# A change to a kernel

A Trainium2 kernel in raw Bass. Each change is traced through the code before it is run; then its result is given, and at the end why.

## The inputs

From the reference program:

~~~python
kernel_name = 'mk_dlrm_tower_d1_rec_r8_09a21f'
~~~

The reference program's inputs, by name, type and shape:

~~~text
dense_ctx: float32 [1024, 16]
ids: int32 [1024, 32]
tbl_0: float32 [1000, 64]
tbl_1: float32 [1000, 64]
tbl_2: float32 [12500, 64]
tbl_3: float32 [1250, 64]
tbl_4: float32 [125000, 64]
tbl_5: float32 [125000, 64]
tbl_6: float32 [1000, 64]
tbl_7: float32 [1250, 64]
tbl_8: float32 [125000, 64]
tbl_9: float32 [1000, 64]
tbl_10: float32 [12500, 64]
tbl_11: float32 [12500, 64]
tbl_12: float32 [1000, 64]
tbl_13: float32 [1250, 64]
tbl_14: float32 [1250, 64]
tbl_15: float32 [1250, 64]
tbl_16: float32 [12500, 64]
tbl_17: float32 [12500, 64]
tbl_18: float32 [1250, 64]
tbl_19: float32 [1000, 64]
tbl_20: float32 [1250, 64]
tbl_21: float32 [12500, 64]
tbl_22: float32 [12500, 64]
tbl_23: float32 [1000, 64]
tbl_24: float32 [1250, 64]
tbl_25: float32 [1250, 64]
tbl_26: float32 [12500, 64]
tbl_27: float32 [1000, 64]
tbl_28: float32 [1000, 64]
tbl_29: float32 [1000, 64]
tbl_30: float32 [1000, 64]
tbl_31: float32 [1000, 64]
W_top1: float32 [512, 512]
b_top1: float32 [512]
W_top2: float32 [512, 256]
b_top2: float32 [256]
W_top3: float32 [256, 1]
L0_rec_W: float32 [496, 64, 64]
~~~

## The kernel

This version passes the check below.

~~~python
from contextlib import ExitStack
import numpy as np
import concourse.bass as bass
from concourse import mybir
ALU = mybir.AluOpType
ACT = mybir.ActivationFunctionType
F32 = mybir.dt.float32
F32R = mybir.dt.float32r
P = 128
B = 1024
F = 32
D = 64
FP = F // 2
HB = 512
HALVES = B // HB
BT = HB // P
NPAIR = F * (F - 1) // 2
NCTX = 16
STEPS = FP * HALVES
UNITS = 2 * NPAIR // 4 + FP // 2
CHUNK = 64
CHUNKS = UNITS // CHUNK
H1, H2 = 512, 256
MLP_BANKS = H1 // P + H2 // P + 1
RING = 3
REDUCE_LAG = 2
REDUCE_BATCH = 3
PRODS = REDUCE_LAG + REDUCE_BATCH
RAW = 2
WSLOTS = 4
GATHERS = 4
X_RING = 4
X_SLOTS = 20
RESIDENT = 6
PIECE = 8
SOME_BY_POOL = (13,9)
ALL_BY_POOL = (13,9)
DVE_PIECES = 1
MLP_STEPS = (2,3,4)
SPREAD = 12
SOON = 1
APART = 4
LO0 = 3
LO1 = 4
G0 = 1
GSTEP = 1
GLEAD = 0
WPULL = 0
def first_pair(i):
    return sum(F - 1 - a for a in range(i))
def step_of(g):
    return g // FP, FP - 1 - g % FP
def resident(g):
    return g % FP < RESIDENT
def fields_to_split(g):
    h, m = step_of(g)
    return [i for i in (2 * m + 1, 2 * m) if i < F - 1 and not (h and resident(g))]
def pool_splits(piece):
    g, i, a, n = piece
    half, s = divmod(g, FP)
    if s >= ALL_BY_POOL[half]:
        return True
    return s >= SOME_BY_POOL[half] and a // PIECE >= DVE_PIECES
def pieces_of_field(i):
    pairs = F - 1 - i
    return [(a, min(PIECE, pairs - a)) for a in range(0, pairs, PIECE)]
def groups_of_step(m):
    return [m] + list(range(FP - 1, m, -1))
def row_fields():
    rows = []
    for g in range(FP):
        m = step_of(g)[1]
        for k in groups_of_step(m):
            if k == m:
                rows.append((NPAIR + m, first_pair(2 * m)))
            else:
                for i in (2 * m, 2 * m + 1):
                    a = first_pair(i) + 2 * k - i - 1
                    rows.append((a, a + 1))
    return rows
def z_row(u):
    return 32 * (u % 4) + 2 * (u % CHUNK // 4)
def w1_rows():
    index = np.zeros((P, CHUNKS), np.int32)
    for u, (a, b) in enumerate(row_fields()):
        index[z_row(u), u // CHUNK] = a
        index[z_row(u) + 1, u // CHUNK] = b
    return index
def make_plan():
    groups, pieces, prepare = [], [], []
    units = 0
    for g in range(STEPS):
        for k in groups_of_step(step_of(g)[1]):
            groups.append((g, k, units))
            units += 1 if k == step_of(g)[1] else 2
        mine = []
        for i in fields_to_split(g):
            for a, n in pieces_of_field(i):
                mine.append(("split_w", len(pieces)))
                pieces.append((g, i, a, n))
        prepare.append((mine, [("transpose", g), ("split_x", (g, 0)), ("split_x", (g, 1))]))
    first = [next(G for G, x in enumerate(groups) if x[0] == g) for g in range(STEPS)] + [len(groups)]
    before = [[] for _ in groups]
    rows = [(odd, t) for odd in (0, 1) for t in range(BT)]
    for g in range(STEPS):
        w, x = prepare[g]
        if g == 0:
            before[0] += [("gather", (a, *row)) for a in range(GATHERS + 1) for row in rows] + w + x
            continue
        begin, end = first[g - 1], first[g]
        if g > FP // 2:
            end -= 2
        if g <= FP:
            at = min(end, begin + SOON)
        else:
            at = min(end, max(first[g - X_RING + 1], end - SPREAD, at + APART))
        for n, piece in enumerate(w):
            spot = max(0, begin - WPULL + n * (end - begin) // len(w))
            before[spot].append(piece)
        before[at] += x[:1]
        if g + GATHERS < STEPS:
            for n, row in enumerate(rows):
                before[at + (GSTEP * n + G0 if g + GATHERS > FP + GLEAD else 0)].append(("gather", (g + GATHERS, *row)))
            if g + GATHERS == FP:
                before[at].append(("gather_w1", 0))
        before[min(end, at + LO0)] += x[1:2]
        before[min(end, at + LO1)] += x[2:]
    plan, done, diagonal = [("context", h) for h in range(HALVES)], 0, -1
    def reduce_up_to(n):
        nonlocal done
        while done < n:
            plan.append(("reduce", done))
            done += 1
    for G, (g, k, u) in enumerate(groups):
        h, m = step_of(g)
        if k == m:
            reduce_up_to(diagonal + 1)
            diagonal = G
            if h and g % FP in MLP_STEPS:
                reduce_up_to(first[FP])
                n = MLP_STEPS.index(g % FP) + 1
                plan += [("layer1_early", 0)] * (n == 1) + [(f"layer{n}", 0)]
        plan += before[G]
        plan.append(("project", G))
        if G + 1 - done >= REDUCE_LAG + REDUCE_BATCH:
            reduce_up_to(done + REDUCE_BATCH)
    plan.append(("layer1_early", HALVES - 1))
    reduce_up_to(len(groups))
    plan += [(f"layer{n}", HALVES - 1) for n in (1, 2, 3)]
    return plan, groups, pieces
def dlrm_tower(nc, dense_ctx, ids, tables, W, W1, b1, W2, b2, W3, w1_index, out):
    plan, groups, pieces = make_plan()
    last_of_chunk = {}
    for G, (g, k, u) in enumerate(groups):
        n = 1 if k == step_of(g)[1] else 2
        for x in range(u, u + n):
            if x % CHUNK == CHUNK - 1:
                last_of_chunk[G] = x // CHUNK
    ctx = ExitStack()
    with ctx:
        def sb(name, shape, dt=F32):
            return ctx.enter_context(nc.sbuf_tensor(name, shape, dt))
        def sem(name):
            return ctx.enter_context(nc.semaphore(name))
        ids_sb = sb("ids_sb", [P, HALVES * BT, F], mybir.dt.int32)
        w1_index_sb = sb("w1_index_sb", [P, CHUNKS], mybir.dt.int32)
        context_rows = sb("context_rows", [P, HALVES * BT, NCTX])
        gathered = sb("gathered", [P, GATHERS, BT, 2, D])
        raw_w = sb("raw_w", [D, RAW, F - 1, D])
        w_split = sb("w_split", [P, WSLOTS, F, D], F32R)
        w_resident = sb("w_resident", [P, 2 * RESIDENT ** 2, D], F32R)
        x_hi = sb("x_hi", [P, X_RING, 2, HB], F32R)
        x_lo = sb("x_lo", [P, X_RING, 2, HB], F32R)
        X = sb("X", [P, X_SLOTS, HB])
        products = sb("products", [P, PRODS, 2, HB])
        diagonal = sb("diagonal", [P, HALVES, HB])
        ident = sb("ident", [P, P])
        ones_window = sb("ones_window", [P, 62])
        diag_window = sb("diag_window", [P, FP, 62])
        z = sb("z", [P, CHUNKS, HB])
        h1 = sb("h1", [P, H1 // P, HB])
        h2 = sb("h2", [P, H2 // P, HB])
        w1_sb = sb("w1_sb", [P, CHUNKS, H1])
        w2_sb = sb("w2_sb", [P, H1 // P, H2])
        w3_sb = sb("w3_sb", [P, H2 // P])
        b1_sb = sb("b1_sb", [P, H1 // P])
        b2_sb = sb("b2_sb", [P, H2 // P])
        y = h1[0:1, 0, :]
        left = ctx.enter_context(nc.psum_tensor("left", [P, RING, 2, HB], F32))
        xT = ctx.enter_context(nc.psum_tensor("xT", [P, HB], F32))
        z_sum = ctx.enter_context(nc.psum_tensor("z_sum", [P, HB], F32))
        ids_loaded = sem("ids_loaded")
        index_loaded = sem("index_loaded")
        context_loaded = sem("context_loaded")
        w1_loaded = sem("w1_loaded")
        mlp_loaded = sem("mlp_loaded")
        raw_loaded = [sem(f"raw_loaded{r}") for r in range(RAW)]
        rows_gathered = [sem(f"rows_gathered{r}") for r in range(GATHERS)]
        constants_zeroed = sem("constants_zeroed")
        ident_ready = sem("ident_ready")
        windows_ready = sem("windows_ready")
        diagonal_zeroed = sem("diagonal_zeroed")
        split_zeroed = sem("split_zeroed")
        transposed = sem("transposed")
        context_placed = sem("context_placed")
        x_hi_natural = sem("x_hi_natural")
        x_copied = sem("x_copied")
        x_lo_natural = sem("x_lo_natural")
        x_hi_doubled = sem("x_hi_doubled")
        x_lo_doubled = sem("x_lo_doubled")
        w_hi_ready = sem("w_hi_ready")
        w_lo_by_dve = sem("w_lo_by_dve")
        w_lo_by_pool = sem("w_lo_by_pool")
        projected = sem("projected")
        multiplied = sem("multiplied")
        reduced = sem("reduced")
        z_copied = sem("z_copied")
        layer_summed = sem("layer_summed")
        layer_copied = sem("layer_copied")
        y_stored = sem("y_stored")
        slot, freed, use, mlp_banks = {}, [], 0, 0
        for what, n in plan:
            if what == "project":
                slot[what, n] = use
                freed.append((multiplied, n + 1))
                use += 1
            elif what in ("layer1_early", "layer2", "layer3"):
                for piece in range(2 if what == "layer1_early" else 1):
                    slot[what.removesuffix("_early"), n, piece] = use
                    mlp_banks += 1 if what == "layer3" else 2
                    freed.append((layer_copied, mlp_banks))
                    use += 1
        def claim(eng, n):
            if n >= RING:
                eng.wait_ge(*freed[n - RING])
            return n % RING
        def groups_through(g):
            return sum(1 for x in groups if x[0] <= g)
        diag_group = [next(G for G, x in enumerate(groups) if x[0] == g) for g in range(STEPS)]
        last_use = {}
        for G, (g, k, u) in enumerate(groups):
            last_use[step_of(g)[0], k] = G
        def units_through(G):
            g, k, u = groups[G]
            return u + (1 if k == step_of(g)[1] else 2)
        loads = [(g, i) for g in range(STEPS) for i in fields_to_split(g)]
        last_piece = {x[:2]: n for n, x in enumerate(pieces)}
        def weights(g, i, part, cell, n):
            s = g % FP
            if resident(g):
                at = 2 * (s * s + (s + 1) * (i % 2)) + cell
                return w_resident[part, at:at + n, :]
            return w_split[part, i % WSLOTS, cell:cell + n, :]
        def wait_w_lo(eng, n):
            by_pool = sum(pool_splits(x) for x in pieces[:n + 1])
            by_dve = n + 1 - by_pool
            if by_pool:
                eng.wait_ge(w_lo_by_pool, by_pool)
            if by_dve:
                eng.wait_ge(w_lo_by_dve, by_dve)
        def x_slot(h, k):
            return (FP * h + FP - 1 - k) % X_SLOTS
        block = ctx.enter_context(nc.Block())
        def split_w_lo(eng, n, made):
            g, i, a, pairs = pieces[n]
            load = loads.index((g, i))
            eng.wait_ge(w_hi_ready, n + 1)
            cell = a + 1 - i % 2
            eng.tensor_tensor(weights(g, i, slice(D, P), cell, pairs), raw_w[:, load % RAW, a:a + pairs, :],
                              weights(g, i, slice(0, D), cell, pairs).bitcast(F32), ALU.subtract).then_inc(made, 1)
        @block.sync
        def _(sp):
            sp.dma_start(ids_sb[:, :, :], ids.rearrange("(t p) f -> p t f", p=P)).then_inc(ids_loaded, 16)
            sp.dma_start(context_rows[:, :, :], dense_ctx.rearrange("(t p) f -> p t f", p=P)).then_inc(context_loaded, 16)
            sp.dma_start(w1_index_sb[:, :], w1_index).then_inc(index_loaded, 16)
            for n, (g, i) in enumerate(loads):
                if n >= RAW:
                    wait_w_lo(sp, last_piece[loads[n - RAW]])
                a, pairs = first_pair(i), F - 1 - i
                sp.dma_start(raw_w[:, n % RAW, 0:pairs, :],
                             W[a:a + pairs].rearrange("p d e -> d p e")).then_inc(raw_loaded[n % RAW], 16)
                if n == 6:
                    sp.dma_start(w2_sb[:, :, :], W2.rearrange("(c p) n -> p c n", p=P)).then_inc(mlp_loaded, 16)
                    with nc.allow_non_contiguous_dma(reason="a few hundred words"):
                        sp.dma_start(w3_sb[:, :], W3.rearrange("(c p) n -> p (c n)", p=P)).then_inc(mlp_loaded, 16)
                        sp.dma_start(b1_sb[:, :], b1.rearrange("(c p) -> p c", p=P)).then_inc(mlp_loaded, 16)
                        sp.dma_start(b2_sb[:, :], b2.rearrange("(c p) -> p c", p=P)).then_inc(mlp_loaded, 16)
            for h in range(HALVES):
                sp.wait_ge(layer_copied, MLP_BANKS * (h + 1))
                sp.dma_start(out[h * HB:(h + 1) * HB, :].rearrange("b o -> o b"), y).then_inc(y_stored, 16)
            sp.wait_ge(y_stored, 16 * HALVES)
        @block.gpsimd
        def _(pool):
            nc.gpsimd.memset(ident[:, :], 0.0).then_inc(constants_zeroed, 1)
            nc.gpsimd.memset(ones_window[:, :], 0.0).then_inc(constants_zeroed, 1)
            nc.gpsimd.memset(diag_window[:, :, :], 0.0).then_inc(constants_zeroed, 1)
            pool.wait_ge(constants_zeroed, 3)
            nc.gpsimd.affine_select(out=ident[:, :], in_=ident[:, :], compare_op=ALU.not_equal, fill=1.0, base=0,
                                    pattern=[[-1, P]], channel_multiplier=1).then_inc(ident_ready, 1)
            pool.wait_ge(ids_loaded, 16)
            def gather(g, odd, t):
                h, m = step_of(g)
                f = 2 * m + odd
                if g >= GATHERS and (odd, t) == (0, 0):
                    pool.wait_ge(transposed, HALVES + g - GATHERS + 1)
                pool.indirect_dma_start(
                    out=gathered[:, g % GATHERS, t, odd, :], out_offset=None, in_=tables[f],
                    in_offset=bass.IndirectOffsetOnAxis(ap=ids_sb[:, h * BT + t, f:f + 1], axis=0),
                ).then_inc(rows_gathered[g % GATHERS], 16)
            def gather_w1():
                pool.wait_ge(index_loaded, 16)
                for c in range(CHUNKS):
                    pool.indirect_dma_start(
                        out=w1_sb[:, c, :], out_offset=None, in_=W1,
                        in_offset=bass.IndirectOffsetOnAxis(ap=w1_index_sb[:, c:c + 1], axis=0),
                    ).then_inc(w1_loaded, 16)
            for what, n in plan:
                if what == "gather":
                    gather(*n)
                elif what == "gather_w1":
                    gather_w1()
                elif what == "split_w" and pool_splits(pieces[n]):
                    split_w_lo(pool, n, w_lo_by_pool)
        @block.vector
        def _(dve):
            nc.vector.memset(diagonal[:, :, :], 0.0).then_inc(diagonal_zeroed, 1)
            nc.vector.memset(w_split[:, 0:WSLOTS:2, 0, :].bitcast(F32), 0.0).then_inc(split_zeroed, 1)
            for g in range(RESIDENT):
                nc.vector.memset(weights(g, 2 * step_of(g)[1], slice(0, P), 0, 1).bitcast(F32), 0.0).then_inc(split_zeroed, 1)
            dve.wait_ge(constants_zeroed, 3)
            nc.vector.memset(ones_window[0:D, 30:31], 1.0).then_inc(windows_ready, 1)
            nc.vector.memset(ones_window[D:P, 31:32], 1.0).then_inc(windows_ready, 1)
            nc.vector.memset(diag_window[D:P, :, 31:32], 1.0).then_inc(windows_ready, 1)
            dve.wait_ge(ident_ready, 1)
            nc.vector.tensor_copy(diag_window[0:NCTX, :, 30], ident[0:NCTX, 0:FP]).then_inc(windows_ready, 1)
            def split_x(g, odd):
                dve.wait_ge(x_hi_natural, 2 * (g + 1))
                dve.wait_ge(x_copied, g + 1)
                h, m = step_of(g)
                if g >= X_RING:
                    dve.wait_ge(projected, groups_through(g - X_RING))
                at = slice(D * odd, D * odd + D)
                nc.vector.tensor_tensor(x_lo[at, g % X_RING, odd, :], X[at, x_slot(h, m), :],
                                        x_hi[at, g % X_RING, odd, :].bitcast(F32), ALU.subtract).then_inc(x_lo_natural, 1)
            def multiply(G):
                g, k, u = groups[G]
                h, m = step_of(g)
                s = slot["project", G] % RING
                dve.wait_ge(projected, G + 1)
                if k == m:
                    if g % FP == 0:
                        dve.wait_ge(context_placed, h + 1)
                    else:
                        dve.wait_ge(reduced, units_through(diag_group[g - 1]))
                    nc.vector.tensor_tensor(diagonal[D:P, h, :], left[D:P, s, 0, :], X[D:P, x_slot(h, k), :],
                                            ALU.mult).then_inc(multiplied, 1)
                    return
                if G >= PRODS:
                    dve.wait_ge(reduced, units_through(G - PRODS))
                nc.vector.tensor_tensor(products[:, G % PRODS, :, :], left[:, s, :, :],
                                        X[:, x_slot(h, k):x_slot(h, k) + 1, :].to_broadcast([P, 2, HB]), ALU.mult).then_inc(multiplied, 1)
            for what, n in plan:
                if what == "split_x":
                    split_x(*n)
                elif what == "split_w" and not pool_splits(pieces[n]):
                    split_w_lo(dve, n, w_lo_by_dve)
                elif what == "project":
                    multiply(n)
        @block.scalar
        def _(act):
            def place_context(h):
                act.wait_ge(transposed, h + 1)
                act.wait_ge(diagonal_zeroed, 1)
                nc.scalar.activation(diagonal[0:NCTX, h, :], xT[0:NCTX, :], ACT.Copy).then_inc(context_placed, 1)
            def read_transposed(g):
                h, m = step_of(g)
                act.wait_ge(transposed, HALVES + g + 1)
                if g >= X_RING:
                    act.wait_ge(projected, groups_through(g - X_RING))
                for odd in (0, 1):
                    at = slice(D * odd, D * odd + D)
                    nc.scalar.activation(x_hi[at, g % X_RING, odd, :], xT[at, :], ACT.Copy).then_inc(x_hi_natural, 1)
                if g >= X_SLOTS:
                    act.wait_ge(multiplied, last_use[step_of(g - X_SLOTS)] + 1)
                nc.scalar.activation(X[:, x_slot(h, m), :], xT[:, :], ACT.Copy).then_inc(x_copied, 1)
                for odd in (0, 1):
                    at, other = slice(D * odd, D * odd + D), slice(D - D * odd, P - D * odd)
                    nc.scalar.activation(x_hi[other, g % X_RING, odd, :], xT[at, :], ACT.Copy).then_inc(x_hi_doubled, 1)
            def double_lo(g, odd):
                act.wait_ge(x_lo_natural, 2 * g + odd + 1)
                at, other = slice(D * odd, D * odd + D), slice(D - D * odd, P - D * odd)
                nc.scalar.activation(x_lo[other, g % X_RING, odd, :], x_lo[at, g % X_RING, odd, :].bitcast(F32),
                                     ACT.Copy).then_inc(x_lo_doubled, 1)
            def round_w(n):
                g, i, a, pairs = pieces[n]
                load = loads.index((g, i))
                act.wait_ge(raw_loaded[load % RAW], 16 * (load // RAW + 1))
                if g >= 2:
                    act.wait_ge(projected, groups_through(g - 2))
                nc.scalar.activation(weights(g, i, slice(0, D), a + 1 - i % 2, pairs),
                                     raw_w[:, load % RAW, a:a + pairs, :], ACT.Copy).then_inc(w_hi_ready, 1)
            def copy_z(G):
                c = last_of_chunk[G]
                act.wait_ge(reduced, CHUNK * (c + 1))
                if c >= CHUNKS:
                    act.wait_ge(layer_summed, MLP_BANKS * (c // CHUNKS - 1) + H1 // P)
                nc.scalar.activation(z[:, c % CHUNKS, :], z_sum[:, :], ACT.Copy).then_inc(z_copied, 1)
            def relu(what, h, piece):
                s = slot[what, h, piece] % RING
                n = MLP_BANKS * h + {"layer1": 0, "layer2": H1 // P}[what] + 2 * piece
                act.wait_ge(mlp_loaded, 64)
                if what == "layer1" and h:
                    act.wait_ge(y_stored, 16 * h)
                for j in (0, 1):
                    c = 2 * piece + j
                    to, bias = (h1, b1_sb) if what == "layer1" else (h2, b2_sb)
                    act.wait_ge(layer_summed, n + j + 1)
                    nc.scalar.activation(to[:, c, :], left[:, s, j, :], ACT.Relu,
                                         bias=bias[:, c:c + 1]).then_inc(layer_copied, 1)
            for what, n in plan:
                if what == "context":
                    place_context(n)
                elif what == "transpose":
                    read_transposed(n)
                elif what == "split_x":
                    double_lo(*n)
                elif what == "split_w":
                    round_w(n)
                elif what == "reduce" and n in last_of_chunk:
                    copy_z(n)
                elif what in ("layer1", "layer2"):
                    for piece in range(2 if what == "layer1" else 1):
                        relu(what, n, piece)
                elif what == "layer3":
                    act.wait_ge(layer_summed, MLP_BANKS * (n + 1))
                    nc.scalar.activation(y, left[0:1, slot[what, n, 0] % RING, 0, :],
                                         ACT.Copy).then_inc(layer_copied, 1)
        @block.tensor
        def _(pe):
            def transpose_context(h):
                if h == 0:
                    pe.wait_ge(ident_ready, 1)
                    pe.wait_ge(context_loaded, 16)
                else:
                    pe.wait_ge(context_placed, h)
                for t in range(BT):
                    ins = nc.tensor.transpose(xT[0:NCTX, t * P:(t + 1) * P], context_rows[:, h * BT + t, :], ident[:, :])
                ins.then_inc(transposed, 1)
            def transpose_x(g):
                pe.wait_ge(rows_gathered[g % GATHERS], 16 * 2 * BT * (g // GATHERS + 1))
                if g == 0:
                    pe.wait_ge(context_placed, HALVES)
                else:
                    pe.wait_ge(x_hi_doubled, 2 * g)
                for t in range(BT):
                    ins = nc.tensor.transpose(xT[:, t * P:(t + 1) * P],
                                              gathered[:, g % GATHERS, t, :, :].rearrange("p a d -> p (a d)"), ident[:, :])
                ins.then_inc(transposed, 1)
            def project(G):
                g, k, u = groups[G]
                m = step_of(g)[1]
                if k == m:
                    pe.wait_ge(x_hi_doubled, 2 * (g + 1))
                    pe.wait_ge(x_lo_doubled, 2 * (g + 1))
                    if fields_to_split(g):
                        wait_w_lo(pe, last_piece[g, 2 * m])
                    pe.wait_ge(split_zeroed, 1 + RESIDENT)
                s = claim(pe, slot["project", G])
                for odd in ([0] if k == m else [0, 1]):
                    w = weights(g, 2 * m + odd, slice(0, P), 2 * (k - m - odd), 2).rearrange("p a e -> p (a e)")
                    nc.tensor.matmul(left[:, s, odd, :], w, x_hi[:, g % X_RING, odd, :], start=True, stop=False)
                    ins = nc.tensor.matmul(left[:, s, odd, :], w, x_lo[:, g % X_RING, odd, :], start=False, stop=True)
                ins.then_inc(projected, 1)
            def reduce(G):
                g, k, u = groups[G]
                h, m = step_of(g)
                if G == 0:
                    pe.wait_ge(windows_ready, 4)
                pe.wait_ge(multiplied, G + 1)
                told = 0
                for j in range(1 if k == m else 2):
                    v = u + j
                    q, t = v % 4, v % CHUNK // 4
                    if v % CHUNK == 0 and v:
                        pe.wait_ge(z_copied, v // CHUNK)
                    window = diag_window[:, m, :] if k == m else ones_window[:, :]
                    ins = nc.tensor.matmul(z_sum[32 * q:32 * q + 32, :], window[:, 30 - 2 * t:62 - 2 * t],
                                           diagonal[:, h, :] if k == m else products[:, G % PRODS, j, :],
                                           start=(t == 0), stop=(t == CHUNK // 4 - 1))
                    if v % CHUNK == CHUNK - 1 and v + 1 < units_through(G):
                        ins.then_inc(reduced, 1)
                        told += 1
                ins.then_inc(reduced, j + 1 - told)
            def layer1(h, early):
                pe.wait_ge(w1_loaded, 16 * CHUNKS)
                pe.wait_ge(z_copied, CHUNKS * (h + 1) - early)
                for piece in (0, 1):
                    s = claim(pe, slot["layer1", h, piece]) if early else slot["layer1", h, piece] % RING
                    for j in (0, 1):
                        n = 2 * piece + j
                        for c in range(CHUNKS - 1) if early else [CHUNKS - 1]:
                            ins = nc.tensor.matmul(left[:, s, j, :], w1_sb[:, c, n * P:(n + 1) * P], z[:, c, :],
                                                   start=(c == 0), stop=(c == CHUNKS - 1))
                        if not early:
                            ins.then_inc(layer_summed, 1)
            def layer2(h):
                pe.wait_ge(mlp_loaded, 64)
                s = claim(pe, slot["layer2", h, 0])
                for n in range(H2 // P):
                    for c in range(H1 // P):
                        if n == 0:
                            pe.wait_ge(layer_copied, MLP_BANKS * h + c + 1)
                        ins = nc.tensor.matmul(left[:, s, n, :], w2_sb[:, c, n * P:(n + 1) * P], h1[:, c, :],
                                               start=(c == 0), stop=(c == H1 // P - 1))
                    ins.then_inc(layer_summed, 1)
            def layer3(h):
                s = claim(pe, slot["layer3", h, 0])
                for c in range(H2 // P):
                    pe.wait_ge(layer_copied, MLP_BANKS * h + H1 // P + c + 1)
                    ins = nc.tensor.matmul(left[0:1, s, 0, :], w3_sb[:, c:c + 1], h2[:, c, :],
                                           start=(c == 0), stop=(c == H2 // P - 1))
                ins.then_inc(layer_summed, 1)
            for what, n in plan:
                if what == "context":
                    transpose_context(n)
                elif what == "transpose":
                    transpose_x(n)
                elif what == "project":
                    project(n)
                elif what == "reduce":
                    reduce(n)
                elif what in ("layer1_early", "layer1"):
                    layer1(n, what == "layer1_early")
                elif what == "layer2":
                    layer2(n)
                elif what == "layer3":
                    layer3(n)
def kernel(**inputs):
    import concourse.bacc as _bacc
    from concourse.bass_utils import run_bass_kernel_spmd as _run
    nc = _bacc.Bacc("TRN2", target_bir_lowering=False, num_devices=1)
    arrays = {}
    def given(name, a):
        a = np.ascontiguousarray(a)
        arrays[f"in_{name}_dram"] = a
        return nc.dram_tensor(f"in_{name}_dram", a.shape, mybir.dt.from_np(a.dtype), kind="ExternalInput").ap()
    tables = [given(f"tbl_{f}", inputs[f"tbl_{f}"]) for f in range(F)]
    args = [given(n, inputs[n]) for n in ("L0_rec_W", "W_top1", "b_top1", "W_top2", "b_top2", "W_top3")]
    ctx_and_ids = [given(n, inputs[n]) for n in ("dense_ctx", "ids")]
    index = given("w1_rows", w1_rows())
    out = nc.dram_tensor("out_0_dram", (B, 1), F32, kind="ExternalOutput").ap()
    dlrm_tower(nc, *ctx_and_ids, tables, *args, index, out)
    r = _run(nc, [arrays], core_ids=[0])
    return r.results[0]["out_0_dram"]
~~~

## The check

Each version is built for the chip and then run in the instruction-level simulator with its race detector on. The run must end, and the outputs must be finite and agree with the reference within bounds. A version can fail by a data race, a semaphore race, a deadlock, NaN or inf, wrong values, a read of memory that it has not written, or a refusal by the build. The simulator fills memory that was never written with NaN and refuses most reads of bytes that still belong to an earlier tile.

## Change 1, to the kernel above

~~~diff
--- before.py
+++ after.py
@@ -33,19 +33,23 @@
 X_SLOTS = 20
 RESIDENT = 6
 PIECE = 8
-SOME_BY_POOL = (13,9)
+SOME_BY_POOL = (13,7)
 ALL_BY_POOL = (13,9)
 DVE_PIECES = 1
-MLP_STEPS = (2,3,4)
-SPREAD = 12
+MLP_STEPS = (1,2,3)
+SPREAD = 10
 SOON = 1
-APART = 4
+APART = 2
 LO0 = 3
-LO1 = 4
-G0 = 1
+LO1 = 3
+G0 = 2
 GSTEP = 1
-GLEAD = 0
+GLEAD = 4
 WPULL = 0
+GEND = 0
+GFROM = 6
+GRATE = 8
+GOFF = 0
 def first_pair(i):
     return sum(F - 1 - a for a in range(i))
 def step_of(g):
@@ -120,7 +124,10 @@
         before[at] += x[:1]
         if g + GATHERS < STEPS:
             for n, row in enumerate(rows):
-                before[at + (GSTEP * n + G0 if g + GATHERS > FP + GLEAD else 0)].append(("gather", (g + GATHERS, *row)))
+                spot = at + (GSTEP * n + G0 if g + GATHERS > FP + GLEAD else 0)
+                if g + GATHERS < FP + GEND:
+                    spot = max(spot, first[GFROM] + (len(rows) * (g + GATHERS - GFROM - 1) + n) * GRATE // 8 - GOFF)
+                before[spot].append(("gather", (g + GATHERS, *row)))
             if g + GATHERS == FP:
                 before[at].append(("gather_w1", 0))
         before[min(end, at + LO0)] += x[1:2]
~~~

### Trace

1. The hunks, in order.
 - `SOME_BY_POOL = (13,7)`: in half 1, pieces of steps 7 and 8 with `a // PIECE >= 1` move from DVE to Pool. This touches `w_split`, `w_lo_by_pool` and `w_lo_by_dve`.
 - `MLP_STEPS = (1,2,3)`: the first half's layers move one step earlier. This touches ring slots of `left`, plus `layer_summed` and `layer_copied`.
 - `SPREAD = 10`, `APART = 2`: the position `at` of the transposes for g > 16.
 - `LO1 = 3`: the position of the second `split_x`.
 - `G0 = 2`, `GLEAD = 4`: where gathers of late steps sit.
 - New `GEND = 0`, `GFROM = 6`, `GRATE = 8`, `GOFF = 0`.
 - The gather line: steps below `FP + GEND` = 16 take a computed `spot`. This touches `gathered`, `rows_gathered` and Pool's program order. No tensor shape changes.

2. Positions. Step g has 1 + g % 16 groups, so `first[g]` = g(g+1)/2 for g up to 16: first[6] = 21, first[11] = 66, first[12] = 78, first[16] = 136. In the second half `first[16+s]` = 136 + s(s+1)/2, and there are 272 groups. For the last gather-issuing iteration, g = 27, `end` is 202 - 2 = 200 and `at` is at most 200. The last spot is then at most 200 + 2 + 7 = 209, inside `before`. The highest position of the low-part splits is bounded by `min(end, ...)`. There is no index error when the plan is made.

3. Pool's share of the weight splits. Could a piece be awaited on the wrong semaphore? `wait_w_lo` calls the same `pool_splits` that the issuing loops call, and both engines walk pieces in plan order. The prefix counts stay right. `split_w_lo` still waits `w_hi_ready` >= n + 1 on either engine. The operands are in SBUF, so GpSimd may take them. In half 0 `pool_splits` is true only for s >= 13, so no Pool split comes before step 13. This closes.

4. MLP steps. At g = 17, m = 14, the plan calls `reduce_up_to(first[FP])` = 136 and then adds `layer1_early` and `layer1`. The diagonal of step 17 is group 137, so all of half 0 is already projected. Slots are rebuilt from the plan and `claim` waits on `freed[n - RING]`. The two layer-1 pieces take two consecutive uses, and `layer1` follows immediately, so no other claimant comes between. Layers 2 and 3 follow at g = 18 and 19. In ordering alone this closes. It also needs `w1_loaded`, which Pool must reach.

5. `at` for g > 16. `max(first[g - X_RING + 1], ...)` is kept, so `transpose` g still comes after the groups of step g - 4. ACT's wait `projected >= groups_through(g - X_RING)` is met by earlier plan entries. `LO1 = 3` places both low splits at one position, in list order (g,0) then (g,1), which matches `x_lo_natural` counts 2g + 1 and 2g + 2. This closes.

6. The new gather spots. For target step a = g + 4 below 16, with `GRATE // 8` acting as factor 1, the spot is max(at, 21 + 8(a - 7) + n).
 - a = 5: 5..12 (at = 1).
 - a = 6: 13..20 (at = 2).
 - a = 7: 21..28.
 - a = 9: 37..44.
 - a = 11: 53..60.
 - a = 12, from g = 8: `at` = first[7] + 1 = 29, so 61..68.
 - a = 13: 69..76. a = 14: 77..84. a = 15: 85..92.

7. Does a gather listed after its own transpose hurt by itself? Step 5 transposes at `at` = first[4] + 1 = 11, while gather n = 7 of step 5 is at 12. The plan is shared, but each engine only follows its own entries. Pool's only gather wait is `pool.wait_ge(transposed, HALVES + g - GATHERS + 1)` on row (0, 0). For step 5 that is 2 + 5 - 4 + 1 = 4, met by transpose 1. Pool then issues all eight gathers with nothing between them needing transpose 5. PE waits and is released. The same holds for steps 6 to 11: step 9 needs `transposed` >= 8, from transpose 5. This closes for those steps.

8. Is Pool's gather order still by step at the border where the formula stops? Target 16 is made at g = 12. There `begin` = first[11] = 66, `end` = 78 - 2 = 76 and `at` = 67. `g + GATHERS > FP + GLEAD` is 16 > 20, false, so the spot is 67. The new branch asks 16 < 16, false. All eight gathers of step 16 therefore land in `before[67]`, followed by `gather_w1`.
 Step 12's gathers are at 61 + n: n = 6 at 67 and n = 7 at 68. In `before[67]` the entry (12, n = 6) was appended at iteration g = 8, ahead of step 16's. Pool's order is thus (12, rows 0..5), (12, row 6), (16, row 0), ..., with (12, row 7) only at position 68. Steps 13, 14 and 15 come later still.

9. What does Pool's (16, row 0) wait for? `g >= GATHERS and (odd, t) == (0, 0)` holds, so it waits `transposed` >= 2 + 16 - 4 + 1 = 15. `transposed` rises by one per context transpose (2) and one per `transpose_x`. Values 3..15 come from steps 0..12, so 15 requires `transpose_x(12)`.

10. What does `transpose_x(12)` wait for? `pe.wait_ge(rows_gathered[g % GATHERS], 16 * 2 * BT * (g // GATHERS + 1))` is `rows_gathered[0]` >= 16 * 8 * 4 = 512. Increments on index 0 come from steps 0, 4, 8, 12, 16 and later. Issued by Pool before its wait are 8 + 8 + 8 + 7 = 31 gathers, 496 in all. The missing 16 must come from (12, row 7), which sits behind the blocked wait, or from a gather of step 16, which is blocked itself. No other engine increments `rows_gathered`.

11. Could an earlier entry release either side? PE follows the plan in order and cannot skip `transpose_x(12)`. Pool cannot skip its wait. The total stays at 496 and `transposed` stays at 14, on every timing. ACT then waits for `transposed` 15 in `read_transposed(12)`, and DVE and SP stop behind them. This is a cycle of two waits.

12. Is anything met before it? The accesses up to there keep their guards. Slot reuse in `gathered` is guarded by the wait on row 0 of each step, which is the first of its eight in Pool order. Gathers of steps 5..12 only start later than before. The half-1 changes of steps 3 to 5 are never reached. No race is found before the stall.

13. Weighing. The certain fault is the order at position 67: Pool waits for transpose 12 before issuing the last gather that transpose 12 needs. It holds on every schedule and comes before all other changed work of the second half. The forecast is a deadlock.

Verdict before the run: it deadlocks (chance of passing: 2 in 100).

### Result

The version deadlocked.

~~~text
DeadlockException: Deadlock detected!
simulate(): machine quiescent with 5 timeline(s) still parked — deadlock:
  Core 0: PE waits for PL, PL waits for PE.
  Core 0: PE is stuck at I-3821 (EventSemaphore, just before kernel.py:463): rows_gathered0 (Sem107) is 496 and must be >= 512. PL I-519 (DMACopy, kernel.py:313) would add 16, but comes 1 instruction after I-518, where PL is stuck; 32 more instructions would add to it.
  Core 0: PL is stuck at I-518 (RegisterMove, just before kernel.py:313): transposed (Sem116) is 14 and must be >= 15. PE I-3825 (Matmult, kernel.py:463) would add 1, but comes 4 instructions after I-3821, where PE is stuck; 19 more instructions would add to it.
  Core 0: SP is stuck at I-108 (DMACopy, kernel.py:287): w_lo_by_dve (Sem124) is 47 and must be >= 48. DVE I-1564 (TensorTensor, kernel.py:276) would add 1, but comes 2 instructions after I-1561, where DVE is stuck; 12 more instructions would add to it.
  Core 0: ACT is stuck at I-2638 (EventSemaphore, just before kernel.py:389): transposed (Sem116) is 14 and must be >= 15. PE I-3825 (Matmult, kernel.py:463) would add 1, but comes 4 instructions after I-3821, where PE is stuck; 19 more instructions would add to it.
  Core 0: DVE is stuck at I-1561 (EventSemaphore, just before kernel.py:367): projected (Sem126) is 67 and must be >= 68. PE I-3830 (Matmult, kernel.py:479) would add 1, but comes 8 instructions after I-3821, where PE is stuck; 204 more instructions would add to it.
~~~

## Trying a fix

Steps 8 to 10 found it: PE at `rows_gathered0` 496 of 512, PL at `transposed` 14 of 15. A repair must list (12, row 7) before step 16's gathers in `before[67]`; `GOFF = 1` moves it from 68 to 67, appended earlier, and leaves the paced gathering in place.

~~~diff
--- before.py
+++ after.py
@@ -50,5 +50,5 @@
 GFROM = 6
 GRATE = 8
-GOFF = 0
+GOFF = 1
 def first_pair(i):
     return sum(F - 1 - a for a in range(i))
~~~

Step 12's gathers now lie at 60 to 67, wholly ahead of (16, row 0), so count 512 is reachable. Steps 13 to 15 lie at 68 to 91; the waits of steps 17 to 19 at 79, 92 and 106 find the rows they need already issued. Pool's first weight splits start at 78, past the late gathers. In the second half each gather lies before its transpose. A race hidden by the stall remains the risk. Chance of passing: 90 in 100.

The patched version passed the check.

The run confirms that the patched order ends with right values and no race found; it was not run on a chip. The patch cures the fault: all rows of step 12 now precede step 16's. It gives up one position of the delay for steps 5 to 15. The margin is nil, since row 7 shares `before[67]` with step 16 and is merely appended earlier. The try is wrong to put the weight splits past the late gathers: Pool's splits of step 13 start at 78, while the gathers of steps 14 and 15 lie at 76 to 91 and those of step 17 at 79, so they mix. That closes no cycle, since those splits need no projection past step 12, and the rows of steps 12 and 13 are issued by position 75. `GEND = 1` is another place to mend, untried here.

## Why change 1 failed

The rule comes from the code: an in-order queue must not wait on a result that needs its own later instruction. Before the change, the steps up to 16 each put all eight rows at one spot `at`, which rises with the step, so no gather of a later step could come ahead of a row of an earlier one. A chip would hang too, since the waits are in the program.

The trace in hindsight. Steps 8 to 10 decided it, and they hold. The failing run left open whether the new `MLP_STEPS`, `SPREAD`, `APART` and the Pool share in half 1 hold, as it stopped earlier. The patched version keeps those values, so the simulator's pass covers them together, in that version. Steps 3 to 5 found no second fault, and the pass shows none.

To carry over. When a change spreads one in-order queue's gathers over a plan for only part of the steps, compare the last spot of the spread steps with the first spot of the unspread ones. Then check that no wait of the later step comes ahead of a gather which that wait depends on.
